# Raw Bass kernel for a pre-norm linear-attention block followed by a top-2 mixture of experts, with a software-pipelined attention and routing phase and a dynamic loop over expert blocks

A Trainium2 kernel in raw Bass, reviewed for correctness before it was run.

## The reference

~~~python
import numpy as np
import jax
import jax.numpy as jnp
def _softmax(x, axis=-1):
    return jax.nn.softmax(x, axis=axis)
def _gelu(x):
    return jax.nn.gelu(x, approximate=True)
def _silu(x):
    return jax.nn.silu(x)
def _sigmoid(x):
    return jax.nn.sigmoid(x)
def _layernorm(x, axis=-1, eps=1e-05):
    m = jnp.mean(x, axis=axis, keepdims=True)
    v = jnp.var(x, axis=axis, keepdims=True)
    return (x - m) / jnp.sqrt(v + eps)
def _scatter_add(tgt, idx, src, axis=0):
    return tgt.at[idx].add(src)
def _segment_sum(src, seg, n):
    return jax.ops.segment_sum(src, seg, n)
kernel_name = 'mk_seq_preln_d1_jaxref_r8_30cbd6'
def setup_inputs(seed: int=0):
    np.random.seed(seed)
    _w = jnp.asarray
    def _L0_attn_setup():
        import jax, jax.numpy as jnp
        import numpy as np
        DIM = 128
        B, N = (8, 512)
        EPS = 1e-06
        key = jax.random.key(seed)
        k1, k2, k3, k4 = jax.random.split(key, 4)
        x = jax.random.normal(k1, (B, N, DIM), dtype=jnp.float32)
        s = 1.0 / np.sqrt(DIM)
        W_qkv = jax.random.uniform(k2, (3 * DIM, DIM), jnp.float32, -s, s)
        W_out = jax.random.uniform(k3, (DIM, DIM), jnp.float32, -s, s)
        b_out = jax.random.uniform(k4, (DIM,), jnp.float32, -s, s)
        return {'x': x, 'W_qkv': W_qkv, 'W_out': W_out, 'b_out': b_out}
    _L0_attn_in = _L0_attn_setup()
    def _L0_ffn_setup():
        import math
        import jax, jax.numpy as jnp
        from jax import lax
        import numpy as np
        E = 16
        K = 2
        CF = 1.25
        key = jax.random.key(seed)
        k0, k1, k2, k3, k4 = jax.random.split(key, 5)
        B, S, D, H = (2, 256, 128, 128)
        scale = 0.02
        return {'x': jax.random.normal(k0, (B, S, D), dtype=jnp.float32), 'router_w': jax.random.normal(k1, (D, E), dtype=jnp.float32) * scale, 'gate_w': jax.random.normal(k2, (E, D, H), dtype=jnp.float32) * scale, 'up_w': jax.random.normal(k3, (E, D, H), dtype=jnp.float32) * scale, 'down_w': jax.random.normal(k4, (E, H, D), dtype=jnp.float32) * scale}
    _L0_ffn_in = _L0_ffn_setup()
    _d = {'L0_attn_x': _L0_attn_in['x'], 'L0_attn_W_qkv': _L0_attn_in['W_qkv'], 'L0_attn_W_out': _L0_attn_in['W_out'], 'L0_attn_b_out': _L0_attn_in['b_out'], 'L0_ffn_router_w': _L0_ffn_in['router_w'], 'L0_ffn_gate_w': _L0_ffn_in['gate_w'], 'L0_ffn_up_w': _L0_ffn_in['up_w'], 'L0_ffn_down_w': _L0_ffn_in['down_w']}
    _x0 = _d['L0_attn_x']
    _d['L0_attn_x'] = jax.random.normal(jax.random.fold_in(jax.random.key(seed), 1), (16, 256, 128), dtype=_x0.dtype)
    del _x0
    return _d
def reference(L0_attn_x, L0_attn_W_qkv, L0_attn_W_out, L0_attn_b_out, L0_ffn_router_w, L0_ffn_gate_w, L0_ffn_up_w, L0_ffn_down_w):
    def _L0_attn_ref(x, W_qkv, W_out, b_out):
        import jax, jax.numpy as jnp
        import numpy as np
        DIM = 128
        B, N = (8, 512)
        EPS = 1e-06
        qkv = jnp.einsum('bnd,ed->bne', x, W_qkv)
        q, k, v = jnp.split(qkv, 3, axis=-1)
        q = jax.nn.relu(q) + EPS
        k = jax.nn.relu(k) + EPS
        kv = jnp.einsum('bnd,bne->bde', k, v)
        z = 1.0 / (jnp.einsum('bnd,bd->bn', q, k.sum(axis=1)) + EPS)
        attn = jnp.einsum('bnd,bde,bn->bne', q, kv, z)
        return jnp.einsum('bne,fe->bnf', attn, W_out) + b_out
    def _L0_ffn_ref(x, router_w, gate_w, up_w, down_w):
        import math
        import jax, jax.numpy as jnp
        from jax import lax
        import numpy as np
        E = 16
        K = 2
        CF = 1.25
        B, S, D = x.shape
        xf = x.reshape(-1, D)
        T = B * S
        capacity = max(1, math.ceil(T * K / E * CF))
        Cbuf = K * capacity
        logits = xf @ router_w
        probs = jax.nn.softmax(logits, axis=-1)
        w, idx = lax.top_k(probs, K)
        oh = jax.nn.one_hot(idx, E, dtype=w.dtype)
        rank = jnp.cumsum(oh, axis=0) - oh
        myrank = jnp.sum(rank * oh, axis=-1)
        keep = myrank < capacity
        w = jnp.where(keep, w, 0.0)
        flat_e = idx.reshape(-1)
        flat_w = w.reshape(-1)
        keep_f = keep.reshape(-1)
        tok = jnp.repeat(jnp.arange(T, dtype=jnp.int32), K)
        ohk = jax.nn.one_hot(flat_e, E, dtype=jnp.int32) * keep_f[:, None].astype(jnp.int32)
        pos = jnp.cumsum(ohk, axis=0) - ohk
        slot = jnp.sum(pos * ohk, axis=-1)
        e_idx = jnp.where(keep_f, flat_e, E)
        dispatch = jnp.full((E + 1, Cbuf), T, dtype=jnp.int32).at[e_idx, slot].set(tok)
        wbuf = jnp.zeros((E + 1, Cbuf), dtype=w.dtype).at[e_idx, slot].set(flat_w)
        dispatch = dispatch[:E]
        wbuf = wbuf[:E]
        x_pad = jnp.concatenate([xf, jnp.zeros((1, D), xf.dtype)], axis=0)
        xe = x_pad[dispatch]
        gate = jnp.einsum('ecd,edh->ech', xe, gate_w)
        up = jnp.einsum('ecd,edh->ech', xe, up_w)
        hidden = jax.nn.silu(gate) * up
        out = jnp.einsum('ech,ehd->ecd', hidden, down_w)
        out = out * wbuf[:, :, None]
        combined = jnp.zeros((T + 1, D), dtype=xf.dtype).at[dispatch.reshape(-1)].add(out.reshape(-1, D))
        return combined[:T].reshape(B, S, D)
    x = L0_attn_x
    x = x + _L0_attn_ref(_layernorm(x, axis=-1), L0_attn_W_qkv, L0_attn_W_out, L0_attn_b_out)
    x = x + _L0_ffn_ref(_layernorm(x, axis=-1), L0_ffn_router_w, L0_ffn_gate_w, L0_ffn_up_w, L0_ffn_down_w)
    return x
_drawn_inputs = setup_inputs
def setup_inputs(seed=0):
    import zlib
    import numpy as np
    out = dict(_drawn_inputs(seed))
    spreads = {}
    factors = {'L0_ffn_router_w': 8.0, 'L0_ffn_gate_w': 8.0, 'L0_ffn_up_w': 8.0, 'L0_ffn_down_w': 8.0}
    for name, (base, spread) in spreads.items():
        noise = np.random.default_rng([zlib.crc32(name.encode()), seed]).standard_normal(out[name].shape)
        drawn = base * np.exp(spread * noise) if base else spread * noise
        out[name] = jnp.asarray(drawn.astype(out[name].dtype))
    for name, factor in factors.items():
        out[name] = (out[name] * factor).astype(out[name].dtype)
    return out
~~~

## The kernel

A first version; none has passed the check yet.

The kernel fuses layer norm, linear attention, a second layer norm, top-2 routing and a capacity-limited expert FFN into one program for five engines, ordered by hand-placed semaphores. The attention and routing phase is skewed: in step s each engine handles the front of batch s, the attention output and second norm of batch s-1, and the ranking of batch s-2. Normalised rows are scattered to per-expert regions in DRAM. Non-empty 256-row blocks then run in pairs through the FFN, and the results are gathered, weighted and added to the residual.

~~~python
import concourse.bass as bass
from concourse import mybir
from concourse.alu_op_type import AluOpType as ALU
from contextlib import ExitStack
def linear_attention_moe(nc, x, w_qkv, w_out, b_out, router_w, gate_w, up_w, down_w,
                         xbuf, ybuf, out):
    F32, BF16 = mybir.dt.float32, mybir.dt.bfloat16
    I32, U32 = mybir.dt.int32, mybir.dt.uint32
    ACT = mybir.ActivationFunctionType
    AX = mybir.AxisListType.X
    P = 128
    NB, N, D = x.shape
    TB = N // P
    NT = NB * TB
    E = router_w.shape[1]
    K = 2
    CAP = -(-NB * N * K * 5 // (E * 4))
    BLK = 256
    A = BLK // P
    MAXB = -(-K * CAP // BLK)
    PITCH = MAXB * BLK + BLK
    SPARE = E * PITCH
    DROPPED = SPARE + BLK
    MAXN = K * NB * N // BLK + E
    MAXN += MAXN % 2
    ATT_EPS, LN_EPS = 1e-6, 1e-5
    with ExitStack() as ctx:
        def sb(name, shape, dt=F32):
            return ctx.enter_context(nc.sbuf_tensor(name, shape, dt))
        def sem(name):
            return ctx.enter_context(nc.semaphore(name))
        banks = [ctx.enter_context(nc.psum_tensor(f"bank{i}", [P, 512], F32)) for i in range(8)]
        wqkv_sb = sb("wqkv_sb", [P, 3, D])
        wout_sb = sb("wout_sb", [P, D])
        brow = sb("brow", [1, D])
        wqT = sb("wqT", [P, D])
        wkT = sb("wkT", [P, D])
        woT = sb("woT", [P, D])
        wvo = sb("wvo", [P, D])
        bias_bc = sb("bias_bc", [P, D])
        rw_sb = sb("rw_sb", [P, E])
        gu_sb = sb("gu_sb", [P, E + 1, 2 * D])
        dn_sb = sb("dn_sb", [P, E + 1, D])
        ident = sb("ident", [P, P])
        ones_row = sb("ones_row", [1, P])
        ones_col = sb("ones_col", [P, 1])
        ones_bf = sb("ones_bf", [P, P], BF16)
        before = sb("before", [P, P], BF16)
        tri_f = sb("tri_f", [P, P])
        minus_half = sb("minus_half", [P, TB])
        iota_i = sb("iota_i", [P, 3, E], I32)
        iota_e = sb("iota_e", [P, E])
        base_e = sb("base_e", [P, E])
        part_i = sb("part_i", [P, 1], I32)
        part = sb("part", [P, 1])
        steps_i = sb("steps_i", [P, MAXB], I32)
        steps_f = sb("steps_f", [P, MAXB])
        zeros = sb("zeros", [P, A * D])
        xs = sb("xs", [P, NT, D])
        slots = sb("slots", [P, NT * K], U32)
        wts = sb("wts", [P, NT, K])
        st1 = sb("st1", [P, 2, TB, 6])
        mv1 = sb("mv1", [P, 2, TB, 2])
        ve1 = sb("ve1", [P, 2, TB])
        rs1 = sb("rs1", [P, 2, TB])
        nb1 = sb("nb1", [P, 2, TB])
        xn = sb("xn", [P, 2, TB, D])
        xnT = sb("xnT", [P, 2, N])
        qT = sb("qT", [P, 2, N])
        kk = sb("kk", [P, 2, TB, D])
        gT = sb("gT", [P, 2, D])
        ms = sb("ms", [P, 2, D + 1])
        den = sb("den", [P, 2, TB])
        zz = sb("zz", [P, 2, TB])
        st2 = sb("st2", [P, 2, TB, 6])
        mv2 = sb("mv2", [P, 2, TB, 2])
        ve2 = sb("ve2", [P, 2, TB])
        rs2 = sb("rs2", [P, 2, TB])
        nb2 = sb("nb2", [P, 2, TB])
        xf = sb("xf", [P, 4, TB, D])
        xfT = sb("xfT", [P, 2, N])
        lmax = sb("lmax", [P, 2, TB])
        lsub = sb("lsub", [P, 2, TB, E])
        ex = sb("ex", [P, 2, TB, E])
        top = sb("top", [P, 2, TB, 8])
        tix = sb("tix", [P, 2, TB, 8], U32)
        esum = sb("esum", [P, 2, TB])
        rsum = sb("rsum", [P, 2, TB])
        wraw = sb("wraw", [P, 2, TB, K])
        oh = sb("oh", [P, 2, TB, K, E], BF16)
        seen = sb("seen", [P, 2, TB, K, E], BF16)
        p1 = sb("p1", [P, 2, TB, E])
        pos = sb("pos", [P, 2, TB, E])
        rsel = sb("rsel", [P, 2, TB, K, E])
        myrank = sb("myrank", [P, 2, TB, K])
        psel = sb("psel", [P, 2, TB, K, E])
        slot = sb("slot", [P, 2, TB, K])
        kept = sb("kept", [P, 2, TB, K])
        slotk = sb("slotk", [P, 2, TB, K])
        cnt = sb("cnt", [P, E])
        cnt2 = sb("cnt2", [P, E])
        tail_f = sb("tail_f", [P, E])
        tail_i = sb("tail_i", [P, E], I32)
        more = sb("more", [P, E, MAXB])
        nblk = sb("nblk", [P, E])
        onesE = sb("onesE", [P, E])
        cum = sb("cum", [P, E])
        done = sb("done", [P, E])
        dblk = sb("dblk", [P, E])
        tab = sb("tab", [P, 2])
        first = sb("first", [P, 1])
        pairs_f = sb("pairs_f", [P, 1])
        pairs_m = sb("pairs_m", [P, 1])
        pairs_i = sb("pairs_i", [P, 1], I32)
        tabT = sb("tabT", [2, P], I32)
        row_i = sb("row_i", [1, P], I32)
        exp_i = sb("exp_i", [1, P], I32)
        xe = sb("xe", [P, 2, A, D])
        xeT = sb("xeT", [P, 2, A * P])
        sg = sb("sg", [P, 2, A, D])
        hh = sb("hh", [P, 2, A, D])
        hT = sb("hT", [P, 2, A * P])
        ye = sb("ye", [P, 2, A, D])
        RING = 8
        yg = sb("yg", [P, RING, K, D])
        yo = sb("yo", [P, 4, D])
        ysum = sb("ysum", [P, 4, D])
        d_w = sem("d_w")
        d_gu, d_dn = sem("d_gu"), sem("d_dn")
        d_x = [sem(f"d_x{i}") for i in range(4)]
        d_zero = sem("d_zero")
        c_pool = sem("c_pool")
        c_dve = sem("c_dve")
        c_w = sem("c_w")
        c_wc = sem("c_wc")
        names = ("st1 mv1 nb1 rs1 ve1 xn xnT_ps xnT qk_ps qk g_ps gT ms_ps ms o_ps den zz xb att "
                 "st2 mv2 ve2 rs2 nb2 xf xfT_ps xfT lg_ps lmax lsub ex top tix esum rsum wraw oh seen0 seen "
                 "rank_ps p1 pos rsel myrank psel slot kept slotk slots").split()
        S = {n: sem("a_" + n) for n in names}
        d_sc = sem("d_sc")
        t_names = "cnt_ps cnt cnt2 tail more nblk cum done dblk tab first tab2 pairs pairs2 tabT_ps tabT tables rowcp".split()
        T = {n: sem("t_" + n) for n in t_names}
        d_tail = sem("d_tail")
        d_tab = sem("d_tab")
        d_xe = [sem(f"d_xe{i}") for i in range(2)]
        d_ye = [sem(f"d_ye{i}") for i in range(2)]
        b_names = "xeT_ps xeT gu_ps sg hh hT_ps hT y_ps ye".split()
        B = {n: sem("b_" + n) for n in b_names}
        y_all = sem("y_all")
        d_yg = [sem(f"d_yg{i}") for i in range(RING)]
        f_sum, f_out = sem("f_sum"), sem("f_out")
        d_out = sem("d_out")
        def need(eng, s, n):
            if not (isinstance(n, int) and n <= 0):
                eng.wait_ge(s, n)
        block = ctx.enter_context(nc.Block())
        x_t = x.rearrange("b (t p) d -> p (b t) d", p=P)
        out_t = out.rearrange("b (t p) d -> p (b t) d", p=P)
        XQ = NT // 4
        A_STEPS = NB + 3
        @block.sync
        def _(sp):
            sp.dma_start(xs[:, 0:XQ, :], x_t[:, 0:XQ, :]).then_inc(d_x[0], 16)
            sp.dma_start(wqkv_sb[:, :, :], w_qkv.rearrange("(c p) d -> p c d", p=P)).then_inc(d_w, 16)
            sp.dma_start(wout_sb[:, :], w_out).then_inc(d_w, 16)
            sp.dma_start(rw_sb[:, :], router_w).then_inc(d_w, 16)
            sp.dma_start(brow[0:1, :], b_out.rearrange("(a d) -> a d", a=1)).then_inc(d_w, 16)
            for i in range(1, 4):
                sp.dma_start(xs[:, i * XQ:(i + 1) * XQ, :], x_t[:, i * XQ:(i + 1) * XQ, :]).then_inc(d_x[i], 16)
            sp.dma_start(gu_sb[:, 0:E, 0:D], gate_w.rearrange("e d h -> d e h")).then_inc(d_gu, 16)
            sp.dma_start(gu_sb[:, 0:E, D:2 * D], up_w.rearrange("e d h -> d e h")).then_inc(d_gu, 16)
            sp.dma_start(dn_sb[:, 0:E, :], down_w.rearrange("e h d -> h e d")).then_inc(d_dn, 16)
            sp.wait_ge(c_pool, 1)
            sp.dma_start(xbuf[SPARE:SPARE + BLK, :].rearrange("(p a) d -> p (a d)", a=A),
                         zeros[:, :]).then_inc(d_zero, 16)
            sp.dma_start(ybuf[DROPPED:DROPPED + 1, :], zeros[0:1, 0:D]).then_inc(d_zero, 16)
            sp.wait_ge(T["tail"], 1)
            sp.wait_ge(d_sc, 16 * NT * K)
            for e in range(0, E, 2):
                r = sp.value_load(tail_i[0:1, e:e + 1], min_val=e * PITCH, max_val=e * PITCH + K * CAP)
                sp.dma_start(xbuf[bass.ds(r, BLK), :].rearrange("(p a) d -> p (a d)", a=A),
                             zeros[:, :]).then_inc(d_tail, 16)
            sp.wait_ge(T["tables"], 2)
            pairs = sp.value_load(pairs_i[0:1, 0:1], min_val=2, max_val=MAXN // 2)
            sp.wait_ge(d_zero, 32)
            sp.wait_ge(d_tail, 16 * E)
            def load(b, u, again):
                if again:
                    sp.wait_ge(B["xeT_ps"], b - 1)
                r = sp.value_load(row_i[0:1, b:b + 1] if isinstance(b, int) else row_i[0:1, bass.ds(b, 1)],
                                  min_val=0, max_val=SPARE)
                sp.dma_start(xe[:, u, :, :].rearrange("p a d -> p (a d)"),
                             xbuf[bass.ds(r, BLK), :].rearrange("(p a) d -> p (a d)", a=A)).then_inc(d_xe[u], 16)
            def store(b, u):
                sp.wait_ge(B["ye"], b + 1)
                r = sp.value_load(row_i[0:1, bass.ds(b, 1)], min_val=0, max_val=SPARE)
                sp.dma_start(ybuf[bass.ds(r, BLK), :].rearrange("(p a) d -> p (a d)", a=A),
                             ye[:, u, :, :].rearrange("p a d -> p (a d)")).then_inc(d_ye[u], 16)
            load(0, 0, False)
            load(1, 1, False)
            with sp.Fori(1, pairs) as i:
                load(2 * i, 0, True)
                store(2 * i - 2, 0)
                load(2 * i + 1, 1, True)
                store(2 * i - 1, 1)
            store(2 * pairs - 2, 0)
            store(2 * pairs - 1, 1)
            sp.wait_ge(d_ye[0], pairs * 16)
            sp.wait_ge(d_ye[1], pairs * 16)
            sp.sem_inc(y_all, 1)
            for g in range(NT // 4):
                sp.wait_ge(f_out, 4 * (g + 1))
                sp.dma_start(out_t[:, 4 * g:4 * g + 4, :], xs[:, 4 * g:4 * g + 4, :]).then_inc(d_out, 16)
            sp.wait_ge(d_out, 16 * (NT // 4))
        @block.gpsimd
        def _(pool):
            nc.gpsimd.memset(zeros[:, :], 0.0).then_inc(c_pool, 1)
            nc.gpsimd.memset(ident[:, :], 0.0).then_inc(c_pool, 1)
            nc.gpsimd.memset(tri_f[:, :], 1.0).then_inc(c_pool, 1)
            nc.gpsimd.memset(minus_half[:, :], -0.5).then_inc(c_pool, 1)
            nc.gpsimd.iota(iota_i[:, 0, :], pattern=[[1, E]], base=0, channel_multiplier=0).then_inc(c_pool, 1)
            nc.gpsimd.iota(iota_i[:, 1, :], pattern=[[PITCH, E]], base=0, channel_multiplier=0).then_inc(c_pool, 1)
            nc.gpsimd.iota(part_i[:, :], pattern=[[0, 1]], base=0, channel_multiplier=1).then_inc(c_pool, 1)
            nc.gpsimd.iota(steps_i[:, :], pattern=[[BLK, MAXB]], base=0, channel_multiplier=0).then_inc(c_pool, 1)
            pool.wait_ge(c_pool, 8)
            nc.gpsimd.affine_select(out=ident[:, :], in_=ident[:, :], compare_op=ALU.not_equal, fill=1.0,
                                    base=0, pattern=[[-1, P]], channel_multiplier=1).then_inc(c_pool, 1)
            nc.gpsimd.affine_select(out=tri_f[:, :], in_=tri_f[:, :], compare_op=ALU.is_gt, fill=0.0,
                                    base=0, pattern=[[1, P]], channel_multiplier=-1).then_inc(c_pool, 1)
            for s in range(NB + 4):
                if s < NB:
                    h = s % 2
                    pool.wait_ge(S["mv1"], s + 1)
                    nc.gpsimd.tensor_scalar(ve1[:, h, :], mv1[:, h, :, 1], LN_EPS, None, ALU.add).then_inc(S["ve1"], 1)
                    pool.wait_ge(S["ve1"], s + 1)
                    nc.gpsimd.tensor_tensor(rs1[:, h, :], ve1[:, h, :], minus_half[:, :], ALU.pow).then_inc(S["rs1"], 1)
                b = s - 3
                for c in range(TB * K):
                    if c == 2 and 0 <= s - 1 < NB:
                        g, h = s - 1, (s - 1) % 2
                        pool.wait_ge(S["mv2"], g + 1)
                        nc.gpsimd.tensor_scalar(ve2[:, h, :], mv2[:, h, :, 1], LN_EPS, None, ALU.add).then_inc(S["ve2"], 1)
                        pool.wait_ge(S["ve2"], g + 1)
                        nc.gpsimd.tensor_tensor(rs2[:, h, :], ve2[:, h, :], minus_half[:, :], ALU.pow).then_inc(S["rs2"], 1)
                    if 0 <= b < NB:
                        if c == 0:
                            pool.wait_ge(S["slots"], b + 1)
                        j = c // K
                        col = (TB * b + j) * K + c % K
                        nc.gpsimd.indirect_dma_start(
                            out=xbuf, out_offset=bass.IndirectOffsetOnAxis(ap=slots[:, col:col + 1], axis=0),
                            in_=xf[:, b % 4, j, :], in_offset=None,
                            bounds_check=SPARE - 1, oob_is_err=False).then_inc(d_sc, 16)
            pool.wait_ge(y_all, 1)
            for j in range(NT):
                if j >= RING:
                    pool.wait_ge(f_out, j - RING + 1)
                for k in range(K):
                    nc.gpsimd.indirect_dma_start(
                        out=yg[:, j % RING, k, :], out_offset=None, in_=ybuf,
                        in_offset=bass.IndirectOffsetOnAxis(ap=slots[:, j * K + k:j * K + k + 1], axis=0),
                        ).then_inc(d_yg[j % RING], 16)
        @block.scalar
        def _(act):
            ORDER = []
            act.wait_ge(c_w, 1)
            nc.scalar.activation(wqT[:, :], banks[0][:, 0:D], ACT.Copy)
            nc.scalar.activation(wkT[:, :], banks[0][:, D:2 * D], ACT.Copy)
            nc.scalar.activation(woT[:, :], banks[0][:, 2 * D:3 * D], ACT.Copy)
            nc.scalar.activation(bias_bc[:, :], banks[0][:, 3 * D:4 * D], ACT.Copy).then_inc(c_wc, 1)
            act.wait_ge(c_w, 2)
            nc.scalar.activation(wvo[:, :], banks[2][:, 0:D], ACT.Copy).then_inc(c_wc, 1)
            for s in range(NB + 3):
                g, hg = s - 1, (s - 1) % 2
                if 0 <= g < NB:
                    act.wait_ge(S["ms_ps"], g + 1)
                    nc.scalar.activation(ms[:, hg, :], banks[3][:, 0:D + 1], ACT.Copy).then_inc(S["ms"], 1)
                if s < NB:
                    h = s % 2
                    act.wait_ge(S["nb1"], s + 1)
                    for j in range(TB):
                        ins = nc.scalar.activation(xn[:, h, j, :], xs[:, TB * s + j, :], ACT.Identity,
                                                   bias=nb1[:, h, j:j + 1], scale=rs1[:, h, j:j + 1])
                    ins.then_inc(S["xn"], 1)
                    act.wait_ge(S["xnT_ps"], s + 1)
                    nc.scalar.activation(xnT[:, h, :], banks[0][:, 0:N], ACT.Copy).then_inc(S["xnT"], 1)
                if 0 <= g < NB:
                    act.wait_ge(S["nb2"], g + 1)
                    if g >= 4:
                        act.wait_ge(d_sc, 16 * TB * K * (g - 3))
                    for j in range(TB):
                        ins = nc.scalar.activation(xf[:, g % 4, j, :], xs[:, TB * g + j, :], ACT.Identity,
                                                   bias=nb2[:, hg, j:j + 1], scale=rs2[:, hg, j:j + 1])
                    ins.then_inc(S["xf"], 1)
                    act.wait_ge(S["xfT_ps"], g + 1)
                    nc.scalar.activation(xfT[:, hg, :], banks[5][:, 0:N], ACT.Copy).then_inc(S["xfT"], 1)
                    act.wait_ge(S["lsub"], g + 1)
                    nc.scalar.activation(ex[:, hg, :, :], lsub[:, hg, :, :], ACT.Exp).then_inc(S["ex"], 1)
                if s < NB:
                    act.wait_ge(S["g_ps"], s + 1)
                    nc.scalar.activation(gT[:, h, :], banks[2][:, 0:D], ACT.Copy).then_inc(S["gT"], 1)
            act.wait_ge(T["tail"], 1)
            act.wait_ge(d_sc, 16 * NT * K)
            for e in range(1, E, 2):
                r = act.value_load(tail_i[0:1, e:e + 1], min_val=e * PITCH, max_val=e * PITCH + K * CAP)
                act.dma_start(xbuf[bass.ds(r, BLK), :].rearrange("(p a) d -> p (a d)", a=A),
                              zeros[:, :]).then_inc(d_tail, 16)
            act.wait_ge(T["tables"], 2)
            pairs = act.value_load(pairs_i[0:1, 0:1], min_val=2, max_val=MAXN // 2)
            def xeT_copy(b, u):
                act.wait_ge(B["xeT_ps"], b + 1)
                nc.scalar.activation(xeT[:, u, :], banks[u][:, 0:A * P], ACT.Copy).then_inc(B["xeT"], 1)
            def silu(b, u):
                act.wait_ge(B["gu_ps"], b + 1)
                gate = banks[2 + u][:, :].rearrange("p (a h) -> p a h", a=A)[:, :, 0:D]
                nc.scalar.activation(sg[:, u, :, :], gate, ACT.Silu).then_inc(B["sg"], 1)
            def y_copy(b, u, again):
                act.wait_ge(B["y_ps"], b + 1)
                if again is not None:
                    act.wait_ge(d_ye[u], again)
                nc.scalar.activation(ye[:, u, :, :], banks[6 + u][:, 0:A * D].rearrange("p (a d) -> p a d", a=A),
                                     ACT.Copy).then_inc(B["ye"], 1)
            xeT_copy(0, 0)
            xeT_copy(1, 1)
            silu(0, 0)
            xeT_copy(2, 0)
            silu(1, 1)
            y_copy(0, 0, None)
            xeT_copy(3, 1)
            silu(2, 0)
            y_copy(1, 1, None)
            with act.Fori(2, pairs) as i:
                xeT_copy(2 * i, 0)
                silu(2 * i - 1, 1)
                y_copy(2 * i - 2, 0, 16 * i - 16)
                xeT_copy(2 * i + 1, 1)
                silu(2 * i, 0)
                y_copy(2 * i - 1, 1, 16 * i - 16)
            silu(2 * pairs - 1, 1)
            y_copy(2 * pairs - 2, 0, 16 * pairs - 16)
            y_copy(2 * pairs - 1, 1, 16 * pairs - 16)
        @block.vector
        def _(dve):
            dve.wait_ge(c_pool, 10)
            nc.vector.tensor_copy(before[:, :], tri_f[:, :]).then_inc(c_dve, 1)
            nc.vector.memset(ones_bf[:, :], 1.0).then_inc(c_dve, 1)
            nc.vector.memset(ones_row[:, :], 1.0).then_inc(c_dve, 1)
            nc.vector.memset(ones_col[:, :], 1.0).then_inc(c_dve, 1)
            nc.vector.tensor_copy(iota_e[:, :], iota_i[:, 0, :]).then_inc(c_dve, 1)
            nc.vector.tensor_copy(base_e[:, :], iota_i[:, 1, :]).then_inc(c_dve, 1)
            nc.vector.tensor_copy(part[:, :], part_i[:, :]).then_inc(c_dve, 1)
            nc.vector.tensor_copy(steps_f[:, :], steps_i[:, :]).then_inc(c_dve, 1)
            nc.vector.memset(seen[:, 0, 0, :, :], 0.0).then_inc(c_dve, 1)
            nc.vector.memset(gu_sb[:, E, :], 0.0).then_inc(c_dve, 1)
            nc.vector.memset(dn_sb[:, E, :], 0.0).then_inc(c_dve, 1)
            nc.vector.memset(onesE[:, :], 1.0).then_inc(c_dve, 1)
            dve.wait_ge(c_dve, 12)
            dve.wait_ge(c_wc, 1)
            def stats(st, s, h, name):
                for j in range(TB):
                    ins = nc.vector.bn_stats(st[:, h, j, :], xs[:, TB * s + j, :])
                ins.then_inc(S[name], 1)
            def aggr(mv, st, s, h, frm, name):
                dve.wait_ge(S[frm], s + 1)
                for j in range(TB):
                    ins = nc.vector.bn_aggr(mv[:, h, j, :], st[:, h, j, :])
                ins.then_inc(S[name], 1)
            def neg_bias(nb, mv, rs, s, h, frm, name):
                dve.wait_ge(S[frm], s + 1)
                nc.vector.scalar_tensor_tensor(out=nb[:, h, :], in0=mv[:, h, :, 0], scalar=-1.0, in1=rs[:, h, :],
                                               op0=ALU.mult, op1=ALU.mult).then_inc(S[name], 1)
            def top2(b, h):
                dve.wait_ge(S["ex"], b + 1)
                for j in range(TB):
                    ins = nc.vector.max(top[:, h, j, :], ex[:, h, j, :])
                ins.then_inc(S["top"], 1)
                nc.vector.reduce_sum(esum[:, h, :], ex[:, h, :, :], AX).then_inc(S["esum"], 1)
                dve.wait_ge(S["top"], b + 1)
                for j in range(TB):
                    ins = nc.vector.max_index(tix[:, h, j, :], top[:, h, j, :], ex[:, h, j, :])
                ins.then_inc(S["tix"], 1)
                dve.wait_ge(S["esum"], b + 1)
                nc.vector.reciprocal(rsum[:, h, :], esum[:, h, :]).then_inc(S["rsum"], 1)
                dve.wait_ge(S["tix"], b + 1)
                nc.vector.tensor_tensor(oh[:, h, :, :, :],
                                        iota_e[:, :].unsqueeze(1).unsqueeze(1).to_broadcast([P, TB, K, E]),
                                        tix[:, h, :, 0:K].unsqueeze(3).to_broadcast([P, TB, K, E]),
                                        ALU.is_equal).then_inc(S["oh"], 1)
                dve.wait_ge(S["rsum"], b + 1)
                nc.vector.tensor_tensor(wraw[:, h, :, :], top[:, h, :, 0:K],
                                        rsum[:, h, :].unsqueeze(2).to_broadcast([P, TB, K]), ALU.mult).then_inc(S["wraw"], 1)
                dve.wait_ge(S["oh"], b + 1)
                need(dve, S["seen"], b)
                nc.vector.tensor_tensor(seen[:, h, 1, :, :], seen[:, h, 0, :, :], oh[:, h, 0, :, :],
                                        ALU.add).then_inc(S["seen0"], 1)
                dve.wait_ge(S["seen0"], b + 1)
                need(dve, S["rank_ps"], b)
                nc.vector.tensor_tensor(seen[:, 1 - h, 0, :, :], seen[:, h, 1, :, :], oh[:, h, 1, :, :],
                                        ALU.add).then_inc(S["seen"], 1)
            def attended(b, h):
                dve.wait_ge(S["o_ps"], b + 1)
                o = banks[4][:, 0:TB * (D + 1)].rearrange("p (t d) -> p t d", t=TB)
                nc.vector.tensor_scalar(den[:, h, :], o[:, :, D], ATT_EPS, None, ALU.add).then_inc(S["den"], 1)
                dve.wait_ge(S["den"], b + 1)
                nc.vector.reciprocal(zz[:, h, :], den[:, h, :]).then_inc(S["zz"], 1)
                dve.wait_ge(S["zz"], b + 1)
                dve.wait_ge(S["xb"], b + 1)
                for j in range(TB):
                    t = TB * b + j
                    ins = nc.vector.scalar_tensor_tensor(out=xs[:, t, :], in0=o[:, j, 0:D], scalar=zz[:, h, j:j + 1],
                                                         in1=xs[:, t, :], op0=ALU.mult, op1=ALU.add)
                ins.then_inc(S["att"], 1)
            def add_bias(b):
                dve.wait_ge(S["xn"], b + 1)
                nc.vector.tensor_tensor(xs[:, TB * b:TB * b + TB, :], xs[:, TB * b:TB * b + TB, :],
                                        bias_bc[:, :].unsqueeze(1).to_broadcast([P, TB, D]), ALU.add).then_inc(S["xb"], 1)
            def place(b, h):
                dve.wait_ge(S["rank_ps"], b + 1)
                rk = banks[7][:, 0:TB * K * E].rearrange("p (t k e) -> p t k e", t=TB, k=K)
                nc.vector.tensor_tensor(rsel[:, h, :, :, :], rk, oh[:, h, :, :, :], ALU.mult).then_inc(S["rsel"], 1)
                nc.vector.scalar_tensor_tensor(out=p1[:, h, :, :], in0=rk[:, :, 1, :], scalar=float(CAP),
                                               in1=base_e[:, :].unsqueeze(1).to_broadcast([P, TB, E]),
                                               op0=ALU.min, op1=ALU.add).then_inc(S["p1"], 1)
                dve.wait_ge(S["rsel"], b + 1)
                nc.vector.reduce_sum(myrank[:, h, :, :], rsel[:, h, :, :, :], AX).then_inc(S["myrank"], 1)
                dve.wait_ge(S["p1"], b + 1)
                nc.vector.scalar_tensor_tensor(out=pos[:, h, :, :], in0=rk[:, :, 0, :], scalar=float(CAP),
                                               in1=p1[:, h, :, :], op0=ALU.min, op1=ALU.add).then_inc(S["pos"], 1)
                dve.wait_ge(S["myrank"], b + 1)
                nc.vector.tensor_scalar(kept[:, h, :, :], myrank[:, h, :, :], float(CAP), None,
                                        ALU.is_lt).then_inc(S["kept"], 1)
                dve.wait_ge(S["pos"], b + 1)
                nc.vector.tensor_tensor(psel[:, h, :, :, :], pos[:, h, :, :].unsqueeze(2).to_broadcast([P, TB, K, E]),
                                        oh[:, h, :, :, :], ALU.mult).then_inc(S["psel"], 1)
                dve.wait_ge(S["kept"], b + 1)
                nc.vector.tensor_tensor(wts[:, TB * b:TB * b + TB, :], wraw[:, h, :, :], kept[:, h, :, :], ALU.mult)
                dve.wait_ge(S["psel"], b + 1)
                nc.vector.reduce_sum(slot[:, h, :, :], psel[:, h, :, :, :], AX).then_inc(S["slot"], 1)
                dve.wait_ge(S["slot"], b + 1)
                nc.vector.scalar_tensor_tensor(out=slotk[:, h, :, :], in0=slot[:, h, :, :], scalar=float(-DROPPED),
                                               in1=kept[:, h, :, :], op0=ALU.add, op1=ALU.mult).then_inc(S["slotk"], 1)
                dve.wait_ge(S["slotk"], b + 1)
                nc.vector.tensor_scalar(slots[:, TB * K * b:TB * K * (b + 1)],
                                        slotk[:, h, :, :].rearrange("p t k -> p (t k)"), float(DROPPED), None,
                                        ALU.add).then_inc(S["slots"], 1)
            def relu(b, h):
                dve.wait_ge(S["qk_ps"], b + 1)
                nc.vector.tensor_scalar(kk[:, h, :, :], banks[1][:, N:2 * N].rearrange("p (t d) -> p t d", t=TB),
                                        0.0, ATT_EPS, ALU.max, ALU.add)
                nc.vector.tensor_scalar(qT[:, h, :], banks[1][:, 0:N], 0.0, ATT_EPS, ALU.max, ALU.add).then_inc(S["qk"], 1)
            def logits_max(b, h):
                dve.wait_ge(S["lg_ps"], b + 1)
                lg = banks[6][:, 0:TB * E].rearrange("p (t e) -> p t e", t=TB)
                nc.vector.reduce_max(lmax[:, h, :], lg, AX).then_inc(S["lmax"], 1)
                dve.wait_ge(S["lmax"], b + 1)
                nc.vector.tensor_tensor(lsub[:, h, :, :], lg, lmax[:, h, :].unsqueeze(2).to_broadcast([P, TB, E]),
                                        ALU.subtract).then_inc(S["lsub"], 1)
            for s in range(NB + 3):
                h, g, hg, b, hb = s % 2, s - 1, (s - 1) % 2, s - 2, s % 2
                if s < NB:
                    if s % (NB // 4) == 0:
                        dve.wait_ge(d_x[s // (NB // 4)], 16)
                    stats(st1, s, h, "st1")
                if 0 <= b < NB:
                    top2(b, hb)
                if s < NB:
                    aggr(mv1, st1, s, h, "st1", "mv1")
                if 0 <= g < NB:
                    attended(g, hg)
                if s < NB:
                    neg_bias(nb1, mv1, rs1, s, h, "rs1", "nb1")
                if 0 <= g < NB:
                    dve.wait_ge(S["att"], g + 1)
                    stats(st2, g, hg, "st2")
                    aggr(mv2, st2, g, hg, "st2", "mv2")
                if 0 <= b < NB:
                    place(b, hb)
                if s < NB:
                    add_bias(s)
                if 0 <= g < NB:
                    neg_bias(nb2, mv2, rs2, g, hg, "rs2", "nb2")
                if s < NB:
                    relu(s, h)
                if 0 <= g < NB:
                    logits_max(g, hg)
            dve.wait_ge(T["cnt_ps"], 1)
            nc.vector.tensor_scalar(cnt[:, :], banks[7][:, 0:E], float(CAP), None, ALU.min).then_inc(T["cnt"], 1)
            dve.wait_ge(T["cnt"], 1)
            nc.vector.scalar_tensor_tensor(out=cnt2[:, :], in0=banks[7][:, E:2 * E], scalar=float(CAP), in1=cnt[:, :],
                                           op0=ALU.min, op1=ALU.add).then_inc(T["cnt2"], 1)
            dve.wait_ge(T["cnt2"], 1)
            nc.vector.tensor_tensor(tail_i[:, :], cnt2[:, :], base_e[:, :], ALU.add).then_inc(T["tail"], 1)
            nc.vector.tensor_tensor(more[:, :, :], cnt2[:, :].unsqueeze(2).to_broadcast([P, E, MAXB]),
                                    steps_f[:, :].unsqueeze(1).to_broadcast([P, E, MAXB]), ALU.is_gt).then_inc(T["more"], 1)
            dve.wait_ge(T["more"], 1)
            nc.vector.reduce_sum(nblk[:, :], more[:, :, :], AX).then_inc(T["nblk"], 1)
            dve.wait_ge(T["nblk"], 1)
            nc.vector.tensor_tensor_scan(cum[:, :], onesE[:, :], nblk[:, :], 0.0, ALU.mult, ALU.add).then_inc(T["cum"], 1)
            dve.wait_ge(T["cum"], 1)
            nc.vector.tensor_scalar(done[:, :], cum[:, :], part[:, 0:1], None, ALU.is_le).then_inc(T["done"], 1)
            dve.wait_ge(T["done"], 1)
            nc.vector.tensor_tensor(dblk[:, :], done[:, :], nblk[:, :], ALU.mult).then_inc(T["dblk"], 1)
            nc.vector.reduce_sum(tab[:, 0:1], done[:, :], AX).then_inc(T["tab"], 1)
            dve.wait_ge(T["dblk"], 1)
            nc.vector.reduce_sum(first[:, :], dblk[:, :], AX).then_inc(T["first"], 1)
            dve.wait_ge(T["first"], 1)
            nc.vector.tensor_tensor(pairs_f[:, :], part[:, :], first[:, :], ALU.subtract).then_inc(T["pairs"], 1)
            dve.wait_ge(T["pairs"], 1)
            dve.wait_ge(T["tab"], 1)
            nc.vector.tensor_scalar(pairs_m[:, :], pairs_f[:, :], float(BLK), None, ALU.mult).then_inc(T["pairs2"], 1)
            dve.wait_ge(T["pairs2"], 1)
            nc.vector.scalar_tensor_tensor(out=tab[:, 1:2], in0=tab[:, 0:1], scalar=float(PITCH), in1=pairs_m[:, :],
                                           op0=ALU.mult, op1=ALU.add).then_inc(T["tab2"], 1)
            nc.vector.tensor_scalar(pairs_i[:, :], cum[:, E - 1:E], 0.5, 0.25, ALU.mult, ALU.add).then_inc(T["tables"], 1)
            dve.wait_ge(T["tabT_ps"], 1)
            nc.vector.tensor_copy(row_i[:, :], banks[5][0:1, P:2 * P])
            nc.vector.tensor_copy(exp_i[:, :], banks[5][0:1, 0:P]).then_inc(T["tables"], 1)
            dve.wait_ge(T["tables"], 2)
            pairs = dve.value_load(pairs_i[0:1, 0:1], min_val=2, max_val=MAXN // 2)
            def hidden(b, u):
                dve.wait_ge(B["sg"], b + 1)
                upv = banks[2 + u][:, :].rearrange("p (a h) -> p a h", a=A)[:, :, D:2 * D]
                nc.vector.tensor_tensor(hh[:, u, :, :], sg[:, u, :, :], upv, ALU.mult).then_inc(B["hh"], 1)
            def hT_copy(b, u):
                dve.wait_ge(B["hT_ps"], b + 1)
                nc.vector.tensor_copy(hT[:, u, :], banks[4 + u][:, 0:A * P]).then_inc(B["hT"], 1)
            hidden(0, 0)
            hT_copy(0, 0)
            hidden(1, 1)
            with dve.Fori(1, pairs) as i:
                hT_copy(2 * i - 1, 1)
                hidden(2 * i, 0)
                hT_copy(2 * i, 0)
                hidden(2 * i + 1, 1)
            hT_copy(2 * pairs - 1, 1)
            for j in range(NT):
                dve.wait_ge(d_yg[j % RING], 16 * K * (j // RING + 1))
                nc.vector.scalar_tensor_tensor(out=ysum[:, j % 4, :], in0=yg[:, j % RING, 0, :], scalar=wts[:, j, 0:1],
                                               in1=xs[:, j, :], op0=ALU.mult, op1=ALU.add).then_inc(f_sum, 1)
                dve.wait_ge(f_sum, j + 1)
                nc.vector.scalar_tensor_tensor(out=xs[:, j, :], in0=yg[:, j % RING, 1, :], scalar=wts[:, j, 1:2],
                                               in1=ysum[:, j % 4, :], op0=ALU.mult, op1=ALU.add).then_inc(f_out, 1)
        @block.tensor
        def _(pe):
            mm = nc.tensor.matmul
            pe.wait_ge(c_pool, 9)
            pe.wait_ge(c_dve, 3)
            pe.wait_ge(d_w, 64)
            nc.tensor.transpose(banks[0][:, 0:D], wqkv_sb[:, 0, :], ident[:, :])
            nc.tensor.transpose(banks[0][:, D:2 * D], wqkv_sb[:, 1, :], ident[:, :])
            nc.tensor.transpose(banks[0][:, 2 * D:3 * D], wout_sb[:, :], ident[:, :])
            mm(banks[0][:, 3 * D:4 * D], ones_row[:, :], brow[:, :], start=True, stop=True).then_inc(c_w, 1)
            pe.wait_ge(c_wc, 1)
            mm(banks[2][:, 0:D], wqkv_sb[:, 2, :], woT[:, :], start=True, stop=True).then_inc(c_w, 1)
            pe.wait_ge(c_dve, 12)
            pe.wait_ge(c_wc, 2)
            def rank_of(b, h):
                need(pe, S["slots"], b)
                pe.wait_ge(S["seen"], b + 1)
                r = banks[7][:, 0:TB * K * E]
                mm(r, before[:, :], oh[:, h, :, :, :].rearrange("p t k e -> p (t k e)"), start=True, stop=False)
                mm(r, ones_bf[:, :], seen[:, h, :, :, :].rearrange("p t k e -> p (t k e)"), start=False, stop=True).then_inc(S["rank_ps"], 1)
            for s in range(NB + 3):
                h, g, hg, b, hb = s % 2, s - 1, (s - 1) % 2, s - 2, s % 2
                if 0 <= g < NB:
                    pe.wait_ge(S["gT"], g + 1)
                    mm(banks[3][:, 0:D], gT[:, hg, :], wvo[:, :], start=True, stop=True).then_inc(S["ms_ps"], 1)
                if 0 <= b < NB:
                    rank_of(b, hb)
                if s < NB:
                    pe.wait_ge(S["xn"], s + 1)
                    need(pe, S["xnT"], s)
                    for j in range(TB):
                        ins = nc.tensor.transpose(banks[0][:, j * P:(j + 1) * P], xn[:, h, j, :], ident[:, :])
                    ins.then_inc(S["xnT_ps"], 1)
                if 0 <= g < NB:
                    pe.wait_ge(S["ms"], g + 1)
                    need(pe, S["att"], g)
                    for j in range(TB):
                        ins = mm(banks[4][:, j * (D + 1):(j + 1) * (D + 1)], qT[:, hg, j * P:(j + 1) * P], ms[:, hg, :],
                                 start=True, stop=True)
                    ins.then_inc(S["o_ps"], 1)
                if s < NB:
                    pe.wait_ge(S["xnT"], s + 1)
                    need(pe, S["qk"], s)
                    for j in range(TB):
                        mm(banks[1][:, N + j * D:N + (j + 1) * D], xnT[:, h, j * P:(j + 1) * P], wkT[:, :], start=True, stop=True)
                    mm(banks[1][:, 0:N], wqT[:, :], xnT[:, h, :], start=True, stop=True).then_inc(S["qk_ps"], 1)
                if 0 <= g < NB:
                    pe.wait_ge(S["xf"], g + 1)
                    need(pe, S["xfT"], g)
                    for j in range(TB):
                        ins = nc.tensor.transpose(banks[5][:, j * P:(j + 1) * P], xf[:, g % 4, j, :], ident[:, :])
                    ins.then_inc(S["xfT_ps"], 1)
                if s < NB:
                    pe.wait_ge(S["qk"], s + 1)
                    need(pe, S["gT"], s)
                    for j in range(TB):
                        ins = mm(banks[2][:, 0:D], xn[:, h, j, :], kk[:, h, j, :], start=(j == 0), stop=(j == TB - 1))
                    ins.then_inc(S["g_ps"], 1)
                    need(pe, S["ms"], s)
                    for j in range(TB):
                        mm(banks[3][:, D:D + 1], kk[:, h, j, :], ones_col[:, :], start=(j == 0), stop=(j == TB - 1))
                if 0 <= g < NB:
                    pe.wait_ge(S["xfT"], g + 1)
                    need(pe, S["lsub"], g)
                    for j in range(TB):
                        ins = mm(banks[6][:, j * E:(j + 1) * E], xfT[:, hg, j * P:(j + 1) * P], rw_sb[:, :], start=True, stop=True)
                    ins.then_inc(S["lg_ps"], 1)
            pe.wait_ge(S["slots"], NB)
            pe.wait_ge(S["seen"], NB)
            mm(banks[7][:, 0:K * E], ones_bf[:, :], seen[:, NB % 2, 0, :, :].rearrange("p k e -> p (k e)"),
               start=True, stop=True).then_inc(T["cnt_ps"], 1)
            pe.wait_ge(T["tab2"], 1)
            pe.wait_ge(T["tab"], 1)
            for c in range(2):
                ins = mm(banks[5][0:1, c * P:(c + 1) * P], tab[:, c:c + 1], ident[:, :], start=True, stop=True)
            ins.then_inc(T["tabT_ps"], 1)
            pe.wait_ge(T["tables"], 2)
            pe.wait_ge(d_gu, 32)
            pe.wait_ge(d_dn, 16)
            pairs = pe.value_load(pairs_i[0:1, 0:1], min_val=2, max_val=MAXN // 2)
            def expert(b):
                return pe.value_load(exp_i[0:1, bass.ds(b, 1)], min_val=0, max_val=E)
            def transpose_in(b, u, i):
                pe.wait_ge(d_xe[u], 16 * i)
                if b is not None:
                    pe.wait_ge(B["xeT"], b - 1)
                for a in range(A):
                    ins = nc.tensor.transpose(banks[u][:, a * P:(a + 1) * P], xe[:, u, a, :], ident[:, :])
                ins.then_inc(B["xeT_ps"], 1)
            def gate_up(b, u, again):
                e = expert(b)
                pe.wait_ge(B["xeT"], b + 1)
                if again:
                    pe.wait_ge(B["hh"], b - 1)
                for a in range(A):
                    ins = mm(banks[2 + u][:, a * 2 * D:(a + 1) * 2 * D], xeT[:, u, a * P:(a + 1) * P],
                             gu_sb[:, bass.ds(e, 1), :].rearrange("p o h -> p (o h)"), start=True, stop=True)
                ins.then_inc(B["gu_ps"], 1)
            def transpose_hidden(b, u, again):
                pe.wait_ge(B["hh"], b + 1)
                if again:
                    pe.wait_ge(B["hT"], b - 1)
                for a in range(A):
                    ins = nc.tensor.transpose(banks[4 + u][:, a * P:(a + 1) * P], hh[:, u, a, :], ident[:, :])
                ins.then_inc(B["hT_ps"], 1)
            def down(b, u, again):
                e = expert(b)
                pe.wait_ge(B["hT"], b + 1)
                if again:
                    pe.wait_ge(B["ye"], b - 1)
                for a in range(A):
                    ins = mm(banks[6 + u][:, a * D:(a + 1) * D], hT[:, u, a * P:(a + 1) * P],
                             dn_sb[:, bass.ds(e, 1), :].rearrange("p o d -> p (o d)"), start=True, stop=True)
                ins.then_inc(B["y_ps"], 1)
            transpose_in(None, 0, 1)
            transpose_in(None, 1, 1)
            gate_up(0, 0, False)
            transpose_in(2, 0, 2)
            transpose_hidden(0, 0, False)
            gate_up(1, 1, False)
            down(0, 0, False)
            transpose_in(3, 1, 2)
            transpose_hidden(1, 1, False)
            gate_up(2, 0, True)
            down(1, 1, False)
            with pe.Fori(2, pairs) as i:
                transpose_in(2 * i, 0, i + 1)
                transpose_hidden(2 * i - 2, 0, True)
                gate_up(2 * i - 1, 1, True)
                down(2 * i - 2, 0, True)
                transpose_in(2 * i + 1, 1, i + 1)
                transpose_hidden(2 * i - 1, 1, True)
                gate_up(2 * i, 0, True)
                down(2 * i - 1, 1, True)
            transpose_hidden(2 * pairs - 2, 0, True)
            gate_up(2 * pairs - 1, 1, True)
            down(2 * pairs - 2, 0, True)
            transpose_hidden(2 * pairs - 1, 1, True)
            down(2 * pairs - 1, 1, True)
_INS = ['L0_attn_x', 'L0_attn_W_qkv', 'L0_attn_W_out', 'L0_attn_b_out', 'L0_ffn_router_w',
        'L0_ffn_gate_w', 'L0_ffn_up_w', 'L0_ffn_down_w']
def kernel(**inputs):
    import numpy as _np
    import concourse.bacc as _bacc
    from concourse import mybir as _mybir
    from concourse.bass_utils import run_bass_kernel_spmd as _run
    nc = _bacc.Bacc("TRN2", target_bir_lowering=False, num_devices=1)
    arrays, args = {}, []
    for name in _INS:
        a = _np.ascontiguousarray(inputs[name])
        arrays[f"in_{name}_dram"] = a
        args.append(nc.dram_tensor(f"in_{name}_dram", a.shape, _mybir.dt.from_np(a.dtype), kind="ExternalInput").ap())
    f32 = _mybir.dt.float32
    D = inputs['L0_attn_x'].shape[-1]
    rows = 17 * (5 * 256 + 256)
    xbuf = nc.dram_tensor("expert_rows", (rows, D), f32).ap()
    ybuf = nc.dram_tensor("expert_results", (rows, D), f32).ap()
    out = nc.dram_tensor("out_0_dram", tuple(inputs['L0_attn_x'].shape), f32, kind="ExternalOutput").ap()
    linear_attention_moe(nc, *args, xbuf, ybuf, out)
    r = _run(nc, [arrays], core_ids=[0])
    return r.results[0]["out_0_dram"]
~~~

## The check

The check is the build for the chip, then a run in the instruction-level simulator with its race detector on. The run must end, and the outputs must be finite and agree with the reference within bounds. The ways it can end:

A. it passes
B. a data race: two accesses to the same memory (SBUF, PSUM or DRAM) that nothing orders, a PSUM bank conflict among them
C. a semaphore race: a wait that different increments can meet, or an increment or clear that is not ordered with a wait and can change what the wait sees
D. deadlock or hang: instructions wait on each other for ever, whether the build finds the cycle, the simulator stops, or the run times out
E. NaN or inf turns up in an output or on the way
F. wrong values: finite, but they differ from the reference by more than the check allows
G. a read of memory that was never written or still holds another tile's data, or an access out of bounds
H. the build refuses the kernel: no space, an operand or instruction that the hardware rules do not allow, or a check of the builder such as low-precision accumulation
I. the chip stops the program with an error

## The review, before the run

Sizes: NB=16, N=256, TB=2, NT=32, E=16, CAP=640, BLK=256, MAXB=5, PITCH=1536, SPARE=24576, DROPPED=24832, MAXN=48. Both DRAM buffers have 26112 rows, so SPARE+BLK and the DROPPED row fit. The kernel's SBUF tensors take just under 100 KiB per partition. The eight PSUM tensors fill eight banks. About 107 semaphores are used.

**Prologue: safe.**
- `c_pool` reaches 10 and `c_dve` reaches 12; every wait matches the order of the increments.
- The weight copies out of banks 0 and 2 are closed by `c_wc` 1 and 2 before PE reuses those banks.

**Step 0: completes.**
- The chain is st1, mv1, ve1, rs1, nb1, xn, xnT, qk, g_ps, gT.
- `add_bias` waits for `xn`, so it does not overwrite `xs` under ACT's read.

**Step 1 (g=0): the least trustworthy place.** Each engine runs its stream in program order.
- DVE runs `stats`, `aggr`, then `attended(g, hg)`, and only after that `neg_bias(nb1, ...)`. `attended(0)` opens with `dve.wait_ge(S["o_ps"], b + 1)`, so it needs o_ps >= 1.
- PE issues the ms_ps matmul, then `pe.wait_ge(S["xn"], s + 1)`, which needs xn >= 2. The matmuls that raise `o_ps` come after this wait and the transposes behind it.
- ACT copies `ms`, then does `act.wait_ge(S["nb1"], s + 1)`, which needs nb1 >= 2. Only then does it write the second `xn`.
- The second increment of `nb1` is in DVE's `neg_bias`, behind `attended(0)`.

The cycle is DVE on o_ps, PE on xn, ACT on nb1, and back to DVE. No other instruction raises these three semaphores: step 0 left xn=1, nb1=1 and o_ps=0.

Pool does not break the cycle. It finishes `rs1` for s=1 because `mv1` is 2, then waits for `mv2`, which DVE produces after `attended`. SP sits at `sp.wait_ge(T["tail"], 1)`. Nothing can move. The cure is to put `neg_bias(nb1, ...)` before `attended`, or PE's o_ps group before its xn wait.

**Later code, not reached.**
- The xf ring waits on `act.wait_ge(d_sc, 16 * TB * K * (g - 3))`. All 64 scatters share `d_sc`, and a later batch can be in flight. The Trainium skill's "DMA: Bandwidth & Descriptors" page says partial completions of a later DMA can fill such a count. Once the deadlock is cured, this is the next place to doubt.
- `d_yg` has one semaphore per ring slot and is waited at full counts; `f_out` gates reuse. Safe.
- `d_xe[u]` and `d_ye[u]` have one transfer in flight per buffer. Safe.
- Expert-loop counts: every `B[...]` wait in the peeled and looped trips matches b+1 or b-1 for two buffers. Safe.

**Layouts and maths.**
- `wvo` folds W_v and W_out correctly, and `ms` column D carries the key sum.
- `before` keeps j > p, which gives strict prefix ranks. `seen` counts stay at or below 32, exact in bf16.
- Capacity is applied per choice k, as in the reference. Slots are unique because min(rank, CAP) is added over both choices.
- Dropped tokens exceed `bounds_check` on the scatter, read the zeroed DROPPED row on the gather and have weight 0.
- An odd block count runs one dummy block at SPARE with the zero expert. `pairs_i` needs round-to-nearest on conversion (n/2 + 0.25).

**Build.** Matmul outputs stay inside one bank, and two-input DVE instructions take at most one PSUM operand. Mixed-dtype `is_equal` and Pool `pow` carry a small risk of refusal, which would come before the hang.

A 1%, B 3%, C 3%, D 86%, E 0.5%, F 1%, G 1%, H 4%, I 0.5%.

Forecast: D

## The result

The version deadlocked.

~~~text
DeadlockException: Deadlock detected!
simulate(): machine quiescent with 27 timeline(s) still parked — deadlock:
  core 0 I-1449: parked on SemWait { wait: SyncWait { sync_type: semaphore, id: 126, ant_name: Some("a_o_ps"), wait_mode: sem_ge_imm, wait_value: Some(1), wait_reg: None }, receive_overhead_ns: 7 }
  core 0 I-1451: parked on DeviceAcquire { device: Engine { engine: DVE, component: WAIT_STAGE }, role: OTHER, parts: DeviceParts { mask: 65535, mode: 0 } }
  core 0 I-1453: parked on DeviceAcquire { device: Engine { engine: DVE, component: WAIT_STAGE }, role: OTHER, parts: DeviceParts { mask: 65535, mode: 0 } }
  core 0 I-2778: parked on SemWait { wait: SyncWait { sync_type: semaphore, id: 117, ant_name: Some("a_xn"), wait_mode: sem_ge_imm, wait_value: Some(2), wait_reg: None }, receive_overhead_ns: 12 }
  core 0 I-401: parked on SemWait { wait: SyncWait { sync_type: semaphore, id: 132, ant_name: Some("a_mv2"), wait_mode: sem_ge_imm, wait_value: Some(1), wait_reg: None }, receive_overhead_ns: 35 }
  core 0 I-403: parked on DeviceAcquire { device: Engine { engine: Pool, component: WAIT_STAGE }, role: OTHER, parts: DeviceParts { mask: 65535, mode: 0 } }
  core 0 I-405: parked on DeviceAcquire { device: Engine { engine: Pool, component: WAIT_STAGE }, role: OTHER, parts: DeviceParts { mask: 65535, mode: 0 } }
  core 0 I-407: parked on DeviceAcquire { device: Engine { engine: Pool, component: WAIT_STAGE }, role: OTHER, parts: DeviceParts { mask: 65535, mode: 0 } }
  core 0 I-409: parked on DeviceAcquire { device: Engine { engine: Pool, component: WAIT_STAGE }, role: OTHER, parts: DeviceParts { mask: 65535, mode: 0 } }
  core 0 I-411: parked on DeviceAcquire { device: Engine { engine: Pool, component: WAIT_STAGE }, role: OTHER, parts: DeviceParts { mask: 65535, mode: 0 } }
  core 0 I-413: parked on DeviceAcquire { device: Engine { engine: Pool, component: WAIT_STAGE }, role: OTHER, parts: DeviceParts { mask: 65535, mode: 0 } }
  core 0 I-415: parked on DeviceAcquire { device: Engine { engine: Pool, component: WAIT_STAGE }, role: OTHER, parts: DeviceParts { mask: 65535, mode: 0 } }
  core 0 I-418: parked on DeviceAcquire { device: Engine { engine: Pool, component: WAIT_STAGE }, role: OTHER, parts: DeviceParts { mask: 65535, mode: 0 } }
  core 0 I-67: parked on SemWait { wait: SyncWait { sync_type: semaphore, id: 165, ant_name: Some("t_tail"), wait_mode: sem_ge_imm, wait_value: Some(1), wait_reg: None }, receive_overhead_ns: 0 }
[cut]
~~~

## The repair

A later version passed the same check. Against the failing version:

~~~diff
--- before.py
+++ after.py
@@ -137,7 +137,7 @@
                  "st2 mv2 ve2 rs2 nb2 xf xfT_ps xfT lg_ps lmax lsub ex top tix esum rsum wraw oh seen0 seen "
                  "rank_ps p1 pos rsel myrank psel slot kept slotk slots").split()
         S = {n: sem("a_" + n) for n in names}
-        d_sc = sem("d_sc")
+        d_sc = [sem(f"d_sc{i}") for i in range(4)]
         t_names = "cnt_ps cnt cnt2 tail more nblk cum done dblk tab first tab2 pairs pairs2 tabT_ps tabT tables rowcp".split()
         T = {n: sem("t_" + n) for n in t_names}
         d_tail = sem("d_tail")
@@ -175,13 +175,14 @@
                          zeros[:, :]).then_inc(d_zero, 16)
             sp.dma_start(ybuf[DROPPED:DROPPED + 1, :], zeros[0:1, 0:D]).then_inc(d_zero, 16)
             sp.wait_ge(T["tail"], 1)
-            sp.wait_ge(d_sc, 16 * NT * K)
+            for i in range(4):
+                sp.wait_ge(d_sc[i], 4 * NT * K)
             for e in range(0, E, 2):
                 r = sp.value_load(tail_i[0:1, e:e + 1], min_val=e * PITCH, max_val=e * PITCH + K * CAP)
                 sp.dma_start(xbuf[bass.ds(r, BLK), :].rearrange("(p a) d -> p (a d)", a=A),
                              zeros[:, :]).then_inc(d_tail, 16)
             sp.wait_ge(T["tables"], 2)
-            pairs = sp.value_load(pairs_i[0:1, 0:1], min_val=2, max_val=MAXN // 2)
+            pairs = sp.value_load(pairs_i[0:1, 0:1], min_val=0, max_val=MAXN // 2 - 2) + 2
             sp.wait_ge(d_zero, 32)
             sp.wait_ge(d_tail, 16 * E)
             def load(b, u, again):
@@ -250,7 +251,7 @@
                         nc.gpsimd.indirect_dma_start(
                             out=xbuf, out_offset=bass.IndirectOffsetOnAxis(ap=slots[:, col:col + 1], axis=0),
                             in_=xf[:, b % 4, j, :], in_offset=None,
-                            bounds_check=SPARE - 1, oob_is_err=False).then_inc(d_sc, 16)
+                            bounds_check=SPARE - 1, oob_is_err=False).then_inc(d_sc[b % 4], 16)
             pool.wait_ge(y_all, 1)
             for j in range(NT):
                 if j >= RING:
@@ -287,7 +288,7 @@
                 if 0 <= g < NB:
                     act.wait_ge(S["nb2"], g + 1)
                     if g >= 4:
-                        act.wait_ge(d_sc, 16 * TB * K * (g - 3))
+                        act.wait_ge(d_sc[g % 4], 16 * TB * K * (g // 4))
                     for j in range(TB):
                         ins = nc.scalar.activation(xf[:, g % 4, j, :], xs[:, TB * g + j, :], ACT.Identity,
                                                    bias=nb2[:, hg, j:j + 1], scale=rs2[:, hg, j:j + 1])
@@ -300,13 +301,14 @@
                     act.wait_ge(S["g_ps"], s + 1)
                     nc.scalar.activation(gT[:, h, :], banks[2][:, 0:D], ACT.Copy).then_inc(S["gT"], 1)
             act.wait_ge(T["tail"], 1)
-            act.wait_ge(d_sc, 16 * NT * K)
+            for i in range(4):
+                act.wait_ge(d_sc[i], 4 * NT * K)
             for e in range(1, E, 2):
                 r = act.value_load(tail_i[0:1, e:e + 1], min_val=e * PITCH, max_val=e * PITCH + K * CAP)
                 act.dma_start(xbuf[bass.ds(r, BLK), :].rearrange("(p a) d -> p (a d)", a=A),
                               zeros[:, :]).then_inc(d_tail, 16)
             act.wait_ge(T["tables"], 2)
-            pairs = act.value_load(pairs_i[0:1, 0:1], min_val=2, max_val=MAXN // 2)
+            pairs = act.value_load(pairs_i[0:1, 0:1], min_val=0, max_val=MAXN // 2 - 2) + 2
             def xeT_copy(b, u):
                 act.wait_ge(B["xeT_ps"], b + 1)
                 nc.scalar.activation(xeT[:, u, :], banks[u][:, 0:A * P], ACT.Copy).then_inc(B["xeT"], 1)
@@ -511,12 +513,12 @@
             dve.wait_ge(T["pairs2"], 1)
             nc.vector.scalar_tensor_tensor(out=tab[:, 1:2], in0=tab[:, 0:1], scalar=float(PITCH), in1=pairs_m[:, :],
                                            op0=ALU.mult, op1=ALU.add).then_inc(T["tab2"], 1)
-            nc.vector.tensor_scalar(pairs_i[:, :], cum[:, E - 1:E], 0.5, 0.25, ALU.mult, ALU.add).then_inc(T["tables"], 1)
+            nc.vector.tensor_scalar(pairs_i[:, :], cum[:, E - 1:E], 0.5, 0.25 - 2, ALU.mult, ALU.add).then_inc(T["tables"], 1)
             dve.wait_ge(T["tabT_ps"], 1)
             nc.vector.tensor_copy(row_i[:, :], banks[5][0:1, P:2 * P])
             nc.vector.tensor_copy(exp_i[:, :], banks[5][0:1, 0:P]).then_inc(T["tables"], 1)
             dve.wait_ge(T["tables"], 2)
-            pairs = dve.value_load(pairs_i[0:1, 0:1], min_val=2, max_val=MAXN // 2)
+            pairs = dve.value_load(pairs_i[0:1, 0:1], min_val=0, max_val=MAXN // 2 - 2) + 2
             def hidden(b, u):
                 dve.wait_ge(B["sg"], b + 1)
                 upv = banks[2 + u][:, :].rearrange("p (a h) -> p a h", a=A)[:, :, D:2 * D]
@@ -567,12 +569,6 @@
                     mm(banks[3][:, 0:D], gT[:, hg, :], wvo[:, :], start=True, stop=True).then_inc(S["ms_ps"], 1)
                 if 0 <= b < NB:
                     rank_of(b, hb)
-                if s < NB:
-                    pe.wait_ge(S["xn"], s + 1)
-                    need(pe, S["xnT"], s)
-                    for j in range(TB):
-                        ins = nc.tensor.transpose(banks[0][:, j * P:(j + 1) * P], xn[:, h, j, :], ident[:, :])
-                    ins.then_inc(S["xnT_ps"], 1)
                 if 0 <= g < NB:
                     pe.wait_ge(S["ms"], g + 1)
                     need(pe, S["att"], g)
@@ -580,6 +576,12 @@
                         ins = mm(banks[4][:, j * (D + 1):(j + 1) * (D + 1)], qT[:, hg, j * P:(j + 1) * P], ms[:, hg, :],
                                  start=True, stop=True)
                     ins.then_inc(S["o_ps"], 1)
+                if s < NB:
+                    pe.wait_ge(S["xn"], s + 1)
+                    need(pe, S["xnT"], s)
+                    for j in range(TB):
+                        ins = nc.tensor.transpose(banks[0][:, j * P:(j + 1) * P], xn[:, h, j, :], ident[:, :])
+                    ins.then_inc(S["xnT_ps"], 1)
                 if s < NB:
                     pe.wait_ge(S["xnT"], s + 1)
                     need(pe, S["qk"], s)
@@ -619,7 +621,7 @@
             pe.wait_ge(T["tables"], 2)
             pe.wait_ge(d_gu, 32)
             pe.wait_ge(d_dn, 16)
-            pairs = pe.value_load(pairs_i[0:1, 0:1], min_val=2, max_val=MAXN // 2)
+            pairs = pe.value_load(pairs_i[0:1, 0:1], min_val=0, max_val=MAXN // 2 - 2) + 2
             def expert(b):
                 return pe.value_load(exp_i[0:1, bass.ds(b, 1)], min_val=0, max_val=E)
             def transpose_in(b, u, i):
~~~

## Which parts matter

Each of these was run through the same check:

- only the part of the repair at lines 309 to 514 (from `pairs = act.value_load(pairs_i[0:1, 0:1], min_val=2, max_val=MAXN // 2`) of the failing version: deadlocked, as before
- only the part of the repair at lines 519 to 575 (from `pairs = dve.value_load(pairs_i[0:1, 0:1], min_val=2, max_val=MAXN // 2`) of the failing version: deadlocked, as before
- only the part of the repair at lines 583 to 622 (from `if s < NB:`) of the failing version: failed with a data race ("PsumBankConflict: PSUM bank conflict (core 0): Activation READ(bank0) and the earlier PE WRITE(bank0) both use PSUM bank 0, partitions 0-31, and nothing orders them: the earlier instruction is PE instruction #9 and engine Activation is only synchronized with PE instructions through #7. Two engines may not access one 2048-byte PSUM bank within the same 32-partition quadrant at the same time, reads included and whether or not their bytes overlap (here partitions 0-127 on PE and 0-127 on Activation): the bank is one single-ported RAM per partition and the h")
- the repair without its part at lines 519 to 575 (from `pairs = dve.value_load(pairs_i[0:1, 0:1], min_val=2, max_val=MAXN // 2`) of the failing version: failed with a data race ("PsumBankConflict: PSUM bank conflict (core 0): Activation READ(bank0) and the earlier PE WRITE(bank0) both use PSUM bank 0, partitions 0-31, and nothing orders them: the earlier instruction is PE instruction #9 and engine Activation is only synchronized with PE instructions through #7. Two engines may not access one 2048-byte PSUM bank within the same 32-partition quadrant at the same time, reads included and whether or not their bytes overlap (here partitions 0-127 on PE and 0-127 on Activation): the bank is one single-ported RAM per partition and the h")
- the repair without its part at lines 583 to 622 (from `if s < NB:`) of the failing version: deadlocked, as before

## Why

The fault is a cycle of three semaphore waits in step s=1, where g=0. Each engine runs its stream in program order, so the code order of each stream comes first.

- **DVE.** `attended(g, hg)` comes first and opens with `dve.wait_ge(S["o_ps"], b + 1)`, which is o_ps >= 1. `neg_bias(nb1, mv1, rs1, s, h, "rs1", "nb1")` comes after it and makes the second increment of `nb1`.
- **ACT.** `act.wait_ge(S["nb1"], s + 1)`, which is nb1 >= 2, comes first. The normalisation of batch 1, which raises `xn` to 2, comes after it.
- **PE.** `pe.wait_ge(S["xn"], s + 1)`, which is xn >= 2, comes first, with the transposes behind it. The bank 4 matmuls that end in `ins.then_inc(S["o_ps"], 1)` come after both.

So DVE waits for PE, PE for ACT, and ACT for DVE. Step 0 left nb1=1, xn=1 and o_ps=0, and no other line raises them.

The message shows two sides of the cycle. `a_o_ps` with wait value 1 can only be `attended(0)`. `a_xn` with wait value 2 is the PE wait, since the only other wait for xn >= 2 is DVE's `add_bias(1)`, behind the blocked `attended`. ACT's wait on `a_nb1` is not in the printed part, so that side comes from the code.

Pool's wait for `a_mv2` >= 1 and the wait for `t_tail` >= 1 are consequences. `mv2` is produced after `attended`, and `tail` after the whole attention loop.

The repair moves the PE block that waits for `xn` and transposes into bank 0 to a place after the `o_ps` matmuls. Those matmuls need only `ms` >= 1 and `need(pe, S["att"], g)`, which is no wait at g=0. ACT writes `ms` before it waits on `nb1`. `o_ps` now rises, DVE passes `attended` and raises `nb1`, ACT raises `xn`, and PE goes on. This breaks the cycle itself.

The move spans two parts of the repair, and the runs show that both halves are needed.

- **Deletion without the insertion.** No line raises `xnT_ps`, and the run deadlocks. This holds for that part alone and for the full repair without the insertion.
- **Insertion without the deletion.** The transposes are issued twice. Counting PE transposes and matmuls from one, the prologue has five, the first pair of step 0 is #6 and #7, and the duplicate pair is #8 and #9. ACT's wait for `xnT_ps` >= 1 is met by #7. At s=0 `need(pe, S["xnT"], s)` emits nothing, so nothing orders #9's write of bank 0 with ACT's read of it. The message names #9 and #7. This race comes from the half repair and is not in the failing version.

The other changes cannot touch this deadlock, because their code comes later.

- **`pairs` bounds and bias.** The new form stores the count less 2 and adds 2 after the load, so the value is the same if the conversion rounds to nearest, as the review noted it must. It is used only after the attention loop. The part with ACT's load and the new bias, run alone, still deadlocked.
- **Four `d_sc` semaphores.** The first wait on `d_sc` is at g=4, which is step 5. The change removes a real doubt about 64 scatters sharing one count.

The evidence does not settle whether the `d_sc` or `pairs` changes were needed to pass. No run has the complete move without them. The part of this repair that answers the deadlock is the move alone, not run by itself. Moving `neg_bias(nb1, ...)` ahead of `attended` should also break the cycle, not run.

## On a chip

The fault would hang a chip too: the three waits sit in three engines' in-order streams, and no instruction can raise the semaphores they wait on. The code shows the cycle, and the Trainium skill's "Debugging Trainium Hangs" page names unsatisfiable semaphore waits as a cause of kernel hangs, which end in an execute timeout.

## The review in hindsight

The review was right, in both the letter and the cause. The deciding step was to take step 1 and write down, for each engine, which wait stands before which increment: "The second increment of `nb1` is in DVE's `neg_bias`, behind `attended(0)`." It then put numbers to the three semaphores, "step 0 left xn=1, nb1=1 and o_ps=0", and looked for another producer.

The waits it predicted for DVE (o_ps >= 1), PE (xn >= 2), Pool (`mv2`) and SP (`tail`) agree with the printed parked waits. The `nb1` wait it gave for ACT lies outside the printed part.

Of its two cures, "PE's o_ps group before its xn wait" is the one the later version uses. It also named the shared `d_sc` as the next doubt, and the later version splits that semaphore. No run shows whether leaving it whole would have failed the check.

The review did not remark on the `min_val=2` bounds of the `pairs` loads, which the later version rewrites. No run shows that those bounds were a fault.

## What to carry to other kernels

In a software pipeline ordered by hand, take the first step in which two batches overlap and list, per engine, each wait and the increments that come after it in the stream. Follow the waits from engine to engine: a chain that returns to its start is a deadlock, even if every count is right, when none of its waits is already met and no increment outside the chain can meet one. When a block is moved to break such a cycle, its old place must go and its new place must appear together, since here either half alone gave a deadlock or a PSUM bank conflict.
